# A change to a kernel

A Trainium2 kernel in raw Bass for eight cores. Each change is traced through the code before it is run; then its result is given, and at the end why.

## The inputs

From the reference program:

~~~python
kernel_name = 'mk_cond_resid_d2_seqx_r2_6e4bb0'
_drawn_inputs = setup_inputs
def setup_inputs(seed: int=0):
    np.random.seed(seed)
    _w = jnp.asarray
    def _rec_inputs():
        import jax
        import jax.numpy as jnp
        _rk = jax.random.key(seed)
        x = -1.528e-05 + 0.9999 * jax.random.normal(jax.random.fold_in(_rk, 1), (128, 128, 512), jnp.float32)
        _lenS = 128 - jax.random.randint(jax.random.fold_in(_rk, 7), (128,), 0, max(1, 128 // 4) + 1, jnp.int32)
        _lenS2 = 128 - jax.random.randint(jax.random.fold_in(_rk, 8), (128,), 0, max(1, 128 // 4) + 1, jnp.int32)
        cond_1024 = -0.00608245 + 1.00131 * jax.random.normal(jax.random.fold_in(_rk, 11), (128, 512), jnp.float32)
        return (x, cond_1024)
    x, cond_1024 = _rec_inputs()
    def _L0_cond_setup():
        import jax, jax.numpy as jnp
        import numpy as np
        LATENT = 512
        key = jax.random.key(seed)
        k1, k2, k3, k4 = jax.random.split(key, 4)
        B, T, D = (64, 256, LATENT)
        h_t = jax.random.normal(k1, (B, D), dtype=jnp.float32)
        z = jax.random.normal(k2, (B, T, D), dtype=jnp.float32)
        bound = 1.0 / np.sqrt(2 * D)
        W = jax.random.uniform(k3, (D, 2 * D), minval=-bound, maxval=bound, dtype=jnp.float32)
        b = jax.random.uniform(k4, (D,), minval=-bound, maxval=bound, dtype=jnp.float32)
        alpha = jnp.full((D,), 0.1, dtype=jnp.float32)
        return {'h_t': h_t, 'z': z, 'W': W, 'b': b, 'alpha': alpha}
    _L0_cond_all = _L0_cond_setup()
    _L0_cond_in = {k: v for k, v in _L0_cond_all.items() if k in ('W', 'b', 'alpha')}
    del _L0_cond_all
    def _L1_cond_setup():
        import jax, jax.numpy as jnp
        import numpy as np
        N, T, D, H = (64, 256, 512, 512)
        key = jax.random.key(seed)
        k1, k2, k3, k4 = jax.random.split(key, 4)
        x = jax.random.normal(k1, (N, T, D), dtype=jnp.float32)
        h0 = jax.random.normal(k2, (N, H), dtype=jnp.float32)
        Wx = jax.random.normal(k3, (D, H), dtype=jnp.float32) / jnp.sqrt(jnp.float32(D))
        Wh = jax.random.normal(k4, (H, H), dtype=jnp.float32) / jnp.sqrt(jnp.float32(H))
        b = jnp.zeros((H,), dtype=jnp.float32)
        return {'x': x, 'h0': h0, 'Wx': Wx, 'Wh': Wh, 'b': b}
    _L1_cond_all = _L1_cond_setup()
    _L1_cond_in = {k: v for k, v in _L1_cond_all.items() if k in ('Wx', 'Wh', 'b')}
    del _L1_cond_all
    return {'x': x, 'cond_1024': cond_1024, 'L0_cond_W': _L0_cond_in['W'], 'L0_cond_b': _L0_cond_in['b'], 'L0_cond_alpha': _L0_cond_in['alpha'], 'L1_cond_Wx': _L1_cond_in['Wx'], 'L1_cond_Wh': _L1_cond_in['Wh'], 'L1_cond_b': _L1_cond_in['b']}
def setup_inputs(seed=0):
    import zlib
    import numpy as np
    out = dict(_drawn_inputs(seed))
    spreads = {'L0_cond_alpha': (0.10000000149011612, 0.6), 'L1_cond_b': (0.0, 0.1)}
    factors = {'L0_cond_b': 26.719}
    for name, (base, spread) in spreads.items():
        noise = np.random.default_rng([zlib.crc32(name.encode()), seed]).standard_normal(out[name].shape)
        drawn = base * np.exp(spread * noise) if base else spread * noise
        out[name] = jnp.asarray(drawn.astype(out[name].dtype))
    for name, factor in factors.items():
        out[name] = (out[name] * factor).astype(out[name].dtype)
    return out
~~~

## The kernel

This version passes the check below. Parts that the changes do not touch are left out, as marked.

~~~python
from contextlib import ExitStack
import concourse.bass as bass
from concourse import mybir
F32 = mybir.dt.float32
F16 = mybir.dt.float16
BF16 = mybir.dt.bfloat16
I32 = mybir.dt.int32
ALU = mybir.AluOpType
ACT = mybir.ActivationFunctionType
AXIS = mybir.AxisListType
P = 128
CORES = 8
DMA_INC = 16
WARM = 8
CHUNK = (8, 4)
LAG = 8
PIECE = 2
SLOTS0, SLOTS1 = (0, 1), (2, 3)
MANTISSA, BIAS = 23, 127
ROOT = 64
TOP, MOST = 14, 30
EARLY = 2.0 * BIAS + TOP - ROOT
# ... lines 23 to 34 stand in the diff
BIAS_PARTS = 3
def cond_recurrences(nc, x, small, wz, wh0, wx, wh1, out):
    T, K, B = x.shape[1:]
    N0, N1 = T // CHUNK[0], T // CHUNK[1]
    assert T % CHUNK[0] == 0 and x.shape[0] == P and K == 4 and LAG % 4 == 0
    HALVES = (range(K // 2), range(K // 2, K))
    PEAK = 8
# ... lines 42 to 45 left out
    def nth(layer, step, piece=None):
        earlier = 2 * step if layer == 0 else step + max(0, step - ALONE)
        return earlier + (len(pieces(layer, step)) if piece is None else piece + 1)
    def nth_state(layer, step, piece=None):
# ... lines 50 to 54 left out
    with ExitStack() as ctx:
# ... lines 56 to 63 left out
        x_in = sb("x_in", [P, T, K, B])
# ... lines 65 to 70 left out
        w_raw, w_hi, w_lo = ([[sb(f"{name}_in{la}", [P, K, K * P], dt), sb(f"{name}_rec{la}", [P, K, K * P], dt)]
                              for la in range(2)] for name, dt in (("w", F32), ("w_hi", F16), ("w_lo", F16)))
        w_later = [[w_raw[la][W_IN][:, :, :].bitcast(F16)[:, :, n * K * P:(n + 1) * K * P] for n in range(2)]
                   for la in range(2)]
        ident = sb("ident", [P, P])
        ones_row = sb("ones_row", [1, P])
        ones_wide = sb("ones_wide", [P, P])
# ... lines 78 to 84 stand in the diff
        x_peak, x_top, x_field, x_cap = ([sb(f"{name}{e}", shape, dt) for e in range(2)] for name, shape, dt in (
            ("x_peak", [P, 1], F32), ("x_top", [1, 2], F32), ("x_field", [1, 2], I32), ("x_cap", [1, 2], F32)))
        set_signs = sb("set_signs", [1, 4])
        set_offset = per_layer(sb, "set_offset", [1, 4])
        cap_sums = per_layer(sb, "cap_sums", [1, 2])
        sums, set_exp, set_bits, scales, scale_row = (
# ... lines 91 to 93 left out
        inverse, from_first = sb("inverse", [P, 1]), sb("from_first", [P, 1])
        early_inverse, ratio = per_layer(sb, "early_inverse", [P, 1]), per_layer(sb, "ratio", [P, 1])
# ... lines 96 to 99 left out
        parts = [sb(f"x_parts{la}", [P, 2, 2, CHUNK[la], K, B], F16) for la in range(2)]
# ... lines 101 to 108 left out
        acc0_bank = [[bank(f"acc0_{half}{par}") for par in range(2)] for half in range(2)]
        acc0 = [[a[:, :].rearrange("p (n g t b) -> p n g t b", n=2, g=2, b=B) for a in banks] for banks in acc0_bank]
        acc1_bank = [bank(f"acc1_{par}") for par in range(2)]
# ... lines 112 to 123 stand in the diff
        zeroed, table_loaded, warmed = sem("zeroed"), sem("table_loaded"), sem("warmed")
        ident_zeroed, ident_ready, signs_set = sem("ident_zeroed"), sem("ident_ready"), sem("signs_set")
        small_loaded, rows_zeroed = sem("small_loaded"), sem("rows_zeroed")
        x_loaded = [sem(f"x_loaded{n}") for n in range(len(X_ENDS) - 1)]
        w_loaded = [[[sem(f"w_loaded{la}{which}{n}") for n in range(W_PARTS)] for which in range(2)] for la in range(2)]
        b_step, b_turned, b_made, scale_row_made = sem("b_step"), sem("b_turned"), sem("b_made"), per_layer(sem, "scale_row_made")
        square_part_made = sem("square_part_made")
        square_made, squares_turned, cap_step, early_step, early_sent, early_made = (
            [sem(f"{name}{n}") for n in GROUPS] for name in (
                "square_made", "squares_turned", "cap_step", "early_step", "early_sent", "early_made"))
        offset_made, set_step, set_sent, scales_made = (
            per_layer(sem, n) for n in ("offset_made", "set_step", "set_sent", "scales_made"))
        x_peak_part_made, x_peak_made, x_turned, x_step = (
            sem(n) for n in ("x_peak_part_made", "x_peak_made", "x_turned", "x_step"))
        ratio_step, w_later_made = per_layer(sem, "ratio_step"), per_layer(sem, "w_later_made")
        w_hi_made, w_lo_made = ([[sem(f"{n}{la}{which}") for which in range(2)] for la in range(2)]
                                for n in ("w_hi_made", "w_lo_made"))
        leak_made, from_first_made = sem("leak_made"), sem("from_first_made")
        x_first_hi, x_first_lo = per_layer(sem, "x_first_hi"), sem("x_first_lo")
        x_hi_made, x_lo_made = per_layer(sem, "x_hi_made"), per_layer(sem, "x_lo_made")
        in_done, rec_done, z_step, z_made = (per_layer(sem, n) for n in ("in_done", "rec_done", "z_step", "z_made"))
        gate_cleared, gate_made, x_paired, leaked_made, arg0_made = (
            sem(n) for n in ("gate_cleared", "gate_made", "x_paired", "leaked_made", "arg0_made"))
        hi_made, lo_made, h_made = (per_layer(sem, n) for n in ("hi_made", "lo_made", "h_made"))
        x1_made, out_made, stored = sem("x1_made"), sem("out_made"), sem("stored")
        def w_part(a, n, parts=W_PARTS):
            return a[:, n * K // parts:(n + 1) * K // parts]
        def slots():
            for t in range(T + LAG):
                lots = [], []
                if t % 4 in SLOTS0:
                    c = t // CHUNK[0] + 1
                    g = (t % CHUNK[0]) // 4 * 2 + SLOTS0.index(t % 4)
                    if c < N0:
                        lots = [(0, c, g, HALVES[0])], [(0, c, g, HALVES[1])]
                else:
                    d = t // 4 - 1
# ... lines 161 to 176 stand in the diff
            return slice(n * PIECE, (n + 1) * PIECE), chunk, slice(at, at + PIECE)
        def nth_piece(layer, n):
            return n + 1 - (0 if layer else 2 * CHUNK[0] // PIECE)
# ... lines 180 to 186 stand in the diff
        block = ctx.enter_context(nc.Block())
        @block.sync
        def _(sp):
            def load_w(layer, which, src):
                for n in range(W_PARTS):
                    sp.dma_start(w_part(w_raw[layer][which], n), w_part(src, n)).then_inc(w_loaded[layer][which][n], DMA_INC)
            sp.dma_start(small_in[:, :], small).then_inc(small_loaded, DMA_INC)
# ... lines 194 to 206 left out
        def _(pe):
# ... lines 208 to 211 left out
            def turn_squares(group):
                pe.wait_ge(square_made[group], 1)
                for n in range(GROUP_SIZE[group]):
                    mm = nc.tensor.transpose(top_row[group][:, n], square_sum[group][:, n:n + 1], ident[:, :])
                mm.then_inc(squares_turned[group], 1)
            def spread_early(group):
                pe.wait_ge(early_step[group], 2)
                nc.tensor.matmul(early_spread[group], ones_row[:, :], early_bits[group][:, :].bitcast(F32),
# ... lines 220 to 226 stand in the diff
                                 start=True, stop=True).then_inc(set_sent[layer], 1)
            def turn_bias(layer):
                pe.wait_ge(b_step, 2 * BIAS_PARTS)
                for g in range(K):
                    mm = nc.tensor.transpose(b_turned_rows[layer][:, g * P:(g + 1) * P], b_columns[:, :, layer * K + g],
                                             ident[:, :])
# ... lines 233 to 237 left out
            def product_in(layer, c, g, ks):
                acc, first = acc_of(layer, c, g)
# ... lines 240 to 316 left out
            turn_squares(REC0)
            keep_warm(9)
            turn_x_peak(0)
            keep_warm(4)
# ... lines 321 to 327 stand in the diff
            pe.wait_ge(w_lo_made[0][W_REC], W_PIECES)
            for at, t, u, lots in slots():
                if t is not None:
                    if t == EPOCH:
# ... lines 332 to 334 left out
                if u is not None:
                    if u == 0:
                        pe.wait_ge(w_lo_made[1][W_REC], W_PIECES)
                        pe.wait_ge(scales_made[1], 1)
# ... lines 339 to 342 left out
                    else:
                        pe.wait_ge(hi_made[1], nth_state(1, u - 1))
                        product_lo(1, u, range(K), range(K))
# ... lines 346 to 367 stand in the diff
                nc.scalar.activation(w_part(w_hi[layer][which], n, parts), w_part(w_raw[layer][which], n, parts), ACT.Copy,
                                     scale=scale).then_inc(w_hi_made[layer][which], 1)
            def sum_squares(group, column, n, src):
# ... lines 371 to 388 stand in the diff
                    act.wait_ge(in_done[layer], (chunk - 1) * K)
                if layer:
# ... lines 391 to 399 stand in the diff
            act.wait_ge(zeroed, 1)
            nc.scalar.activation(table_out[:, :], zeros[:, :1], ACT.Sigmoid).then_inc(table_loaded, 1)
            act.wait_ge(rows_zeroed, 2)
# ... lines 403 to 424 stand in the diff
                if t is not None:
                    if t == 0:
                        act.wait_ge(gate_cleared, 2)
                    for n, ks in enumerate(HALVES):
                        act.wait_ge(z_made[0], nth(0, t, n))
                        nc.scalar.activation(gate[n][:, :, :, 1], z[0][:, of(ks), :], ACT.Sigmoid,
                                             scale=unscale[0][epoch_of(t)]).then_inc(gate_made, 1)
                    if t >= 4 and t % 2 == 0:
                        act.wait_ge(x1_made, t // 2 - 1)
                    for n, ks in enumerate(HALVES):
                        act.wait_ge(arg0_made, nth(0, t, n))
                        nc.scalar.activation(h[0][:, t % 4, of(ks), :], arg0[:, of(ks), :, 1],
                                             ACT.Tanh).then_inc(h_made[0], 1)
                    if t < T - 1:
                        for n, ks in enumerate(HALVES):
# ... lines 440 to 461 stand in the diff
                    for n, ks in enumerate(pieces(1, u)):
                        act.wait_ge(z_made[1], nth(1, u, n))
                        nc.scalar.activation(h[1][:, u % 4, of(ks)], z[1][:, of(ks), :], ACT.Tanh,
                                             scale=unscale[1][epoch_of(u)]).then_inc(h_made[1], 1)
                    if u < T - 1:
                        for n, ks in enumerate(pieces(1, u)):
                            act.wait_ge(h_made[1], nth(1, u, n))
                            nc.scalar.activation(h_parts[1][:, of(ks), 0, :], h[1][:, u % 4, of(ks)], ACT.Copy,
                                                 scale=STATE).then_inc(hi_made[1], 1)
        @block.vector
# ... lines 472 to 480 stand in the diff
                if group == FIRST:
                    dve.wait_ge(step, 1)
                    nc.vector.tensor_scalar(top[group][:, COND:], top[group][:, COND:], 1.0, None, ALU.max).then_inc(step, 1)
# ... lines 484 to 493 stand in the diff
                dve.wait_ge(step, 1)
# ... lines 495 to 509 stand in the diff
                dve.wait_ge(early_sent[group], 1)
                nc.vector.tensor_copy(early[group][:, :], early_spread[group]).then_inc(early_made[group], 1)
            def find_x_peak_part(n):
                dve.wait_ge(x_loaded[n if n < EPOCH // PEAK else (n + EPOCH // PEAK) // 2], DMA_INC)
                nc.vector.tensor_reduce(x_peak_parts[:, n:n + 1],
                                        x_in[:, n * PEAK:(n + 1) * PEAK].rearrange("p t k b -> p (t k b)"), AXIS.X, ALU.max,
                                        apply_absolute_value=True).then_inc(x_peak_part_made, 1)
            def find_x_peak(epoch):
# ... lines 518 to 563 stand in the diff
            def split_bias():
                dve.wait_ge(small_loaded, DMA_INC)
# ... lines 566 to 573 left out
            def cut_w(layer, which, n, scale, parts):
                dve.wait_ge(w_hi_made[layer][which], n + 1)
# ... lines 576 to 584 stand in the diff
                                               scales[0][0][:, C_X:C_X + 1], parts[0][:, chunk, 0],
                                               ALU.mult, ALU.subtract).then_inc(x_first_lo, 1)
            def first_state(layer):
                for ks in pieces(layer, -1):
                    nc.vector.tensor_scalar(h_parts[layer][:, of(ks), 0, :], h_init[:, of(ks), :],
                                            early[FIRST][:, COND:COND + 1], None, ALU.mult).then_inc(hi_made[layer], 1)
                for n, ks in enumerate(pieces(layer, -1)):
                    dve.wait_ge(hi_made[layer], nth_state(layer, -1, n))
                    nc.vector.scalar_tensor_tensor(h_parts[layer][:, of(ks), 1, :], h_init[:, of(ks), :],
                                                   early[FIRST][:, COND:COND + 1], h_parts[layer][:, of(ks), 0, :],
                                                   ALU.mult, ALU.subtract).then_inc(lo_made[layer], 1)
            def fill_scale_row(layer, epoch):
                dve.wait_ge(ident_ready, 3)
                nc.vector.tensor_scalar(scale_row[layer][epoch][:, :], ones_wide[:, :],
                                        scales[layer][epoch][:, SCALE:SCALE + 1], None,
                                        ALU.mult).then_inc(scale_row_made[layer], 1)
# ... lines 601 to 624 left out
            def cut_h(layer, step):
                for n, ks in enumerate(pieces(layer, step)):
                    dve.wait_ge(hi_made[layer], nth_state(layer, step, n))
                    nc.vector.scalar_tensor_tensor(h_parts[layer][:, of(ks), 1, :], h[layer][:, step % 4, of(ks), :],
                                                   STATE, h_parts[layer][:, of(ks), 0, :],
                                                   ALU.mult, ALU.subtract).then_inc(lo_made[layer], 1)
            def cut_piece(layer, n):
                steps, chunk, at = piece_steps(layer, n)
                dve.wait_ge(x_hi_made[layer], nth_piece(layer, n))
                nc.vector.scalar_tensor_tensor(parts[layer][:, chunk % 2, 1, at], (x1 if layer else x_in)[:, steps],
                                               scales[layer][epoch_of(steps.start)][:, C_X:C_X + 1],
                                               parts[layer][:, chunk % 2, 0, at],
                                               ALU.mult, ALU.subtract).then_inc(x_lo_made[layer], 1)
            nc.vector.memset(zeros[:, :], 0.0).then_inc(zeroed, 1)
# ... lines 639 to 646 stand in the diff
            take_early(FIRST)
            dve.wait_ge(small_loaded, DMA_INC)
            nc.vector.tensor_scalar(leak[:, :], alpha_in[:, :], -1.0, 1.0, ALU.mult, ALU.add).then_inc(leak_made, 1)
# ... lines 650 to 676 stand in the diff
            dve.wait_ge(from_first_made, 2)
            for at, t, u, lots in slots():
# ... lines 679 to 682 left out
                if t is not None:
                    dve.wait_ge(leaked_made, t + 1)
# ... lines 685 to 706 stand in the diff
                if u is not None:
# ... lines 708 to 743 stand in the diff
        def _(pool):
            def leak_state(step, state):
                nc.gpsimd.tensor_tensor(x_leaked[:, step % 4, :, :, 1], state, leak[:, :].unsqueeze(2).broadcast_to([P, K, B]),
                                        ALU.mult).then_inc(leaked_made, 1)
            def pair_x(step):
                at = step % 4
                nc.gpsimd.tensor_copy(x_leaked[:, at:at + 2, :, :, 0], x_in[:, step:step + 2]).then_inc(x_paired, 1)
            nc.gpsimd.memset(ident[:, :], 0.0).then_inc(ident_zeroed, 1)
# ... lines 752 to 788 left out
    k, rows = d // P, batch // CORES
# ... lines 790 to 809 left out
~~~

## The check

Each version is built for the chip and then run in the instruction-level simulator with its race detector on. The run must end, and the outputs must be finite and agree with the reference within bounds. A version can fail by a data race, a semaphore race, a deadlock, NaN or inf, wrong values, a read of memory that it has not written, or a refusal by the build. The simulator fills memory that was never written with NaN and refuses most reads of bytes that still belong to an earlier tile. The race detector takes semaphore waits and drains, with what follows from them, as order. Queue order serves between TensorE's matmuls and transposes, except in the row-tile case below; on another engine it does not order a compute instruction's write after an earlier compute instruction's read, whatever the distance. It also counts as data races, when nothing orders them, two engines on one PSUM bank and 32-partition quadrant, reads included; two matmuls from different row tiles of one tiling mode into one bank and quadrant; and two Pool instructions in which different Q7 cores both read or both write the same 16 partitions, the cores being counted from each operand's start partition. A wait on an engine's compute instruction covers its earlier compute instructions. Most reads of SBUF or PSUM bytes last written under another tensor's name are refused, padding included.

## Change 1, to the kernel above

~~~diff
--- before.py
+++ after.py
@@ -23,12 +23,14 @@
 STATE = 2.0 ** TOP
 W_PARTS, W_PIECES = 2, 4
 EPOCH, EPOCH_TURN = 40, 18
-SQUARES_REC1, TURN_IN1, TURN_REC1, SPREAD1, ROUND_IN1, ROUND_REC1 = 0, 0, 2, 4, 2, 5
+TURN1, ROUND1, TAKE1 = 0, 3, 4
 PEAKS = (0, 0, 0, 0, 0, 0, 0, 1, 1, 1, 1, 1, 1, 1, 1, 1, 1, 1)
-RESCALE = (22, 30)
-SECOND_FROM = 6
-GROUPS = FIRST, REC0, IN1, REC1 = range(4)
-GROUP_SIZE, SQUARE_PARTS = (2, 1, 1, 1), (2, 2, 2, 4)
+ROUNDS = (0, 0, 0, 2, 1, 2, 1, 2)
+CUTS = ((0, 0), (0, 0), (0, 0), (0, 0), (1, 1), (1, 1), (1, 1), (1, 1))
+RESCALE = (24, 32)
+SECOND_FROM = 5
+GROUPS = FIRST, REC0, SECOND = range(3)
+GROUP_SIZE, SQUARE_PARTS = (2, 1, 2), 2
 W_IN, W_REC = range(2)
 COND = 1
 C_X, C_REC, UNSCALE, SCALE = range(4)
@@ -78,7 +80,7 @@
         squares = sb("squares", [P, K * K * P // 2], BF16)
         square_parts, square_sum, top, field, caps, early_exp, early_bits, early = (
             [sb(f"{name}{n}", [rows, GROUP_SIZE[n], *more], dt) for n in GROUPS]
-            for name, rows, more, dt in (("square_parts", P, (4,), F32), ("square_sum", P, (), F32), ("top", 1, (), F32),
+            for name, rows, more, dt in (("square_parts", P, (SQUARE_PARTS,), F32), ("square_sum", P, (), F32), ("top", 1, (), F32),
                                          ("field", 1, (), I32), ("caps", 1, (), F32), ("early_exp", 1, (), I32),
                                          ("early_bits", 1, (), I32), ("early", P, (), F32)))
         x_peak_parts = sb("x_peak_parts", [P, T // PEAK])
@@ -112,12 +114,11 @@
         acc1 = [a[:, :].rearrange("p (n g t b) -> p n g t b", n=2, g=K, b=B) for a in acc1_bank]
         gate_bank = [bank(f"gate{half}") for half in range(2)]
         gate = [a[:, :2 * K // 2 * B].rearrange("p (k b two) -> p k b two", k=K // 2, two=2) for a in gate_bank]
-        spare = [gate_bank[0], gate_bank[0], acc1_bank[1], acc1_bank[1]]
+        spare = [gate_bank[0], gate_bank[0], acc1_bank[1]]
         top_row = [a[0:1, P:P + GROUP_SIZE[n] * P].rearrange("p (n q) -> p n q", q=P) for n, a in enumerate(spare)]
-        early_spread = {n: spare[n][:, P - 4:P - 4 + GROUP_SIZE[n]] for n in (FIRST, IN1)}
-        late_bank = acc0_bank[1][(EPOCH_TURN // CHUNK[0] + 1) % 2]
-        x_top_row = [a[0:1, P:2 * P] for a in (gate_bank[0], late_bank)]
-        spread = [[a[:, P - 12:P - 8], late_bank[:, P - 12 - 4 * la:P - 8 - 4 * la]]
+        early_spread = {n: spare[n][:, P - 4:P - 4 + GROUP_SIZE[n]] for n in (FIRST, SECOND)}
+        x_top_row = gate_bank[0][0:1, P:2 * P]
+        spread = [[a[:, P - 12:P - 8], gate_bank[0][:, P - 16 - 4 * la:P - 12 - 4 * la]]
                   for la, a in enumerate((gate_bank[0], acc1_bank[1]))]
         b_turned_rows = [a[0:BIAS_PARTS, :] for a in gate_bank]
         warm_out = gate_bank[1][:, :]
@@ -161,16 +162,18 @@
                     if 0 < d < N1:
                         g = 2 * SLOTS1.index(t % 4)
                         lots = [(1, d, g, range(K))], [(1, d, g + 1, range(K))]
-                if t == SECOND_FROM + 1:
+                if t == SECOND_FROM + 2:
                     lots = [(1, 0, 0, range(K))], [(1, 0, 1, range(K))]
                 if t == LAG:
                     lots = [(1, 0, 2, range(K)), (1, 0, 3, range(K)), *lots[0]], lots[1]
                 yield t, (t if t < T else None), (t - LAG if t >= LAG else None), lots
         def pieces_of(at):
-            second = [(1, n) for n in range((SECOND_FROM - 1) // 2)] if at == SECOND_FROM else []
             if at % 2 == 0:
                 chunk = at // CHUNK[0] + 2
-                return second + ([(0, chunk * CHUNK[0] // PIECE + at % CHUNK[0] // PIECE)] if chunk < N0 else [])
+                first = [(0, chunk * CHUNK[0] // PIECE + at % CHUNK[0] // PIECE)] if chunk < N0 else []
+                return first + ([(1, 1)] if at == SECOND_FROM + 1 else [])
+            if at == SECOND_FROM:
+                return [(1, 0)]
             return [(1, (at - 3) // 2)] if SECOND_FROM < at <= T + 1 else []
         def piece_steps(layer, n):
             chunk, at = divmod(n * PIECE, CHUNK[layer])
@@ -180,7 +183,11 @@
         def epoch_of(step):
             return int(step >= EPOCH)
         def squares_before(group):
-            return sum(GROUP_SIZE[n] * SQUARE_PARTS[n] for n in range(group))
+            return SQUARE_PARTS * sum(GROUP_SIZE[:group])
+        def second_pieces(counts, at):
+            return range(sum(counts[:at]), sum(counts[:at + 1]))
+        def second_scale(which):
+            return scales[1][0][:, C_REC:C_REC + 1] if which else early[SECOND][:, W_IN:W_IN + 1]
         def peaks_of(at):
             first = EPOCH // PEAK + sum(PEAKS[:at])
             return range(first, first + PEAKS[at]) if at < len(PEAKS) else ()
@@ -220,7 +227,7 @@
                                  start=True, stop=True).then_inc(early_sent[group], 1)
             def turn_x_peak(epoch):
                 pe.wait_ge(x_peak_made, epoch + 1)
-                nc.tensor.transpose(x_top_row[epoch], x_peak[epoch][:, :], ident[:, :]).then_inc(x_turned, 1)
+                nc.tensor.transpose(x_top_row, x_peak[epoch][:, :], ident[:, :]).then_inc(x_turned, 1)
             def spread_set(layer, epoch):
                 pe.wait_ge(set_step[layer], 4 * (epoch + 1))
                 nc.tensor.matmul(spread[layer][epoch], ones_row[:, :], set_bits[layer][epoch][:, :].bitcast(F32),
@@ -321,7 +328,7 @@
             spread_set(0, 0)
             keep_warm(5)
             pe.wait_ge(scale_row_made[0], 1)
-            pe.wait_ge(w_lo_made[0][W_IN], W_PARTS)
+            pe.wait_ge(w_lo_made[0][W_IN], W_PIECES)
             pe.wait_ge(x_first_lo, 1)
             for g in range(K):
                 product_in(0, 0, g, range(K))
@@ -346,22 +353,19 @@
                         pe.wait_ge(lo_made[1], nth_state(1, u - 1))
                         product_hi(1, u, range(K), range(K)).then_inc(rec_done[1], 1)
                 input_products(lots[1])
-                if at == TURN_IN1:
-                    turn_squares(IN1)
-                if at == TURN_IN1 + 1:
-                    spread_early(IN1)
-                if at == TURN_REC1:
-                    turn_squares(REC1)
-                if at == SPREAD1:
+                if at == TURN1:
+                    turn_squares(SECOND)
+                if at == TURN1 + 2:
+                    spread_early(SECOND)
+                if at == TURN1 + 3:
                     spread_set(1, 0)
-                if at == EPOCH_TURN - 1:
+                if at == EPOCH_TURN:
+                    pe.wait_ge(arg0_made, nth(0, t, 0))
                     turn_x_peak(1)
-                if at == EPOCH_TURN:
+                if at == EPOCH_TURN + 3:
+                    pe.wait_ge(arg0_made, nth(0, t, 0))
                     for layer in range(2):
                         spread_set(layer, 1)
-                if at == EPOCH_TURN + 1:
-                    for layer in range(2):
-                        pe.wait_ge(scales_made[layer], 2)
         @block.scalar
         def _(act):
             def round_w(layer, which, n, scale, parts):
@@ -371,18 +375,17 @@
                 size = 1
                 for d in src.shape[1:]:
                     size *= d
-                number = squares_before(group) + column * SQUARE_PARTS[group] + n
+                number = squares_before(group) + column * SQUARE_PARTS + n
                 if number:
                     act.wait_ge(square_part_made, number)
                 nc.scalar.activation(squares[:, :size].rearrange("p (k n) -> p k n", k=src.shape[1]), src, ACT.Square,
                                      accum_out=square_parts[group][:, column, n:n + 1]).then_inc(square_part_made, 1)
-            def sum_weight_squares(group, layer, which, n):
-                parts = SQUARE_PARTS[group]
-                act.wait_ge(w_loaded[layer][which][n * W_PARTS // parts], DMA_INC)
-                sum_squares(group, 0, n, w_part(w_raw[layer][which], n, parts))
+            def sum_weight_squares(group, column, layer, which, n):
+                act.wait_ge(w_loaded[layer][which][n * W_PARTS // SQUARE_PARTS], DMA_INC)
+                sum_squares(group, column, n, w_part(w_raw[layer][which], n, SQUARE_PARTS))
             def round_first(chunk):
                 nc.scalar.activation(parts[0][:, chunk, 0], x_in[:, chunk * CHUNK[0]:(chunk + 1) * CHUNK[0]], ACT.Copy,
-                                     scale=c_x[0][0]).then_inc(x_first_hi[chunk], 1)
+                                     scale=scales[0][0][:, C_X:C_X + 1]).then_inc(x_first_hi[chunk], 1)
             def round_piece(layer, n):
                 steps, chunk, at = piece_steps(layer, n)
                 if at.start == 0 and chunk >= 2:
@@ -391,9 +394,10 @@
                     act.wait_ge(x1_made, n + 1)
                 nc.scalar.activation(parts[layer][:, chunk % 2, 0, at], (x1 if layer else x_in)[:, steps], ACT.Copy,
                                      scale=c_x[layer][epoch_of(steps.start)]).then_inc(x_hi_made[layer], 1)
-            def load_scales(layer, epoch):
+            def load_x_scale(layer, epoch):
                 act.wait_ge(scales_made[layer], epoch + 1)
                 act.reg_load(c_x[layer][epoch], scales[layer][epoch][0:1, C_X:C_X + 1].bitcast(I32))
+            def load_unscale(layer, epoch):
                 act.reg_load(unscale[layer][epoch], scales[layer][epoch][0:1, UNSCALE:UNSCALE + 1].bitcast(I32))
             c_x, unscale = ([[act.alloc_register(f"{name}{layer}{epoch}") for epoch in range(2)] for layer in range(2)]
                             for name in ("c_x", "unscale"))
@@ -403,22 +407,29 @@
             for layer in range(2):
                 act.wait_ge(b_turned, layer + 1)
                 nc.scalar.activation(b_stat[layer][:BIAS_PARTS, :], b_turned_rows[layer], ACT.Copy).then_inc(b_made, 1)
-            for n in range(SQUARE_PARTS[FIRST]):
-                sum_weight_squares(FIRST, 0, W_IN, n)
+            for n in range(SQUARE_PARTS):
+                sum_weight_squares(FIRST, W_IN, 0, W_IN, n)
             act.wait_ge(small_loaded, DMA_INC)
-            for n in range(SQUARE_PARTS[FIRST]):
+            for n in range(SQUARE_PARTS):
                 sum_squares(FIRST, COND, n, h_init[:, of(HALVES[n])])
-            sum_weight_squares(REC0, 0, W_REC, 0)
+            sum_weight_squares(REC0, 0, 0, W_REC, 0)
             act.wait_ge(early_made[FIRST], 1)
-            round_w(0, W_IN, 0, early[FIRST][:, W_IN:W_IN + 1], W_PARTS)
-            sum_weight_squares(REC0, 0, W_REC, 1)
-            round_w(0, W_IN, 1, early[FIRST][:, W_IN:W_IN + 1], W_PARTS)
-            sum_weight_squares(IN1, 1, W_IN, 0)
-            load_scales(0, 0)
+            for n in range(2):
+                round_w(0, W_IN, n, early[FIRST][:, W_IN:W_IN + 1], W_PIECES)
+            sum_weight_squares(REC0, 0, 0, W_REC, 1)
+            for n in range(2, W_PIECES):
+                round_w(0, W_IN, n, early[FIRST][:, W_IN:W_IN + 1], W_PIECES)
+            sum_weight_squares(SECOND, W_IN, 1, W_IN, 0)
+            sum_weight_squares(SECOND, W_IN, 1, W_IN, 1)
+            act.wait_ge(scales_made[0], 1)
+            round_first(0)
             for n in range(W_PIECES):
                 round_w(0, W_REC, n, scales[0][0][:, C_REC:C_REC + 1], W_PIECES)
             round_first(1)
-            sum_weight_squares(IN1, 1, W_IN, 1)
+            load_x_scale(0, 0)
+            load_unscale(0, 0)
+            for n in range(SQUARE_PARTS):
+                sum_weight_squares(SECOND, W_REC, 1, W_REC, n)
             for at, t, u, lots in slots():
                 for piece in pieces_of(at):
                     round_piece(*piece)
@@ -440,22 +451,22 @@
                             act.wait_ge(h_made[0], nth(0, t, n))
                             nc.scalar.activation(h_parts[0][:, of(ks), 0, :], h[0][:, t % 4, of(ks), :], ACT.Copy,
                                                  scale=STATE).then_inc(hi_made[0], 1)
-                if SQUARES_REC1 <= at < SQUARES_REC1 + 2:
-                    for n in range(2):
-                        sum_weight_squares(REC1, 1, W_REC, 2 * (at - SQUARES_REC1) + n)
-                if at == ROUND_IN1:
-                    act.wait_ge(early_made[IN1], 1)
-                if ROUND_IN1 <= at < ROUND_IN1 + 2:
-                    for n in range(2):
-                        round_w(1, W_IN, 2 * (at - ROUND_IN1) + n, early[IN1][:, 0:1], W_PIECES)
-                if at == ROUND_REC1:
-                    load_scales(1, 0)
-                if ROUND_REC1 <= at < ROUND_REC1 + 2:
-                    for n in range(2):
-                        round_w(1, W_REC, 2 * (at - ROUND_REC1) + n, scales[1][0][:, C_REC:C_REC + 1], W_PIECES)
-                if at == EPOCH_TURN + 1:
-                    for layer in range(2):
-                        load_scales(layer, 1)
+                if at == TAKE1:
+                    load_x_scale(1, 0)
+                    load_unscale(1, 0)
+                for n in second_pieces(ROUNDS, at):
+                    which, piece = divmod(n, W_PIECES)
+                    if piece == 0:
+                        act.wait_ge(scales_made[1] if which else early_made[SECOND], 1)
+                    round_w(1, which, piece, second_scale(which), W_PIECES)
+                if at == EPOCH_TURN + 4:
+                    load_x_scale(0, 1)
+                if at == EPOCH_TURN + 5:
+                    load_unscale(0, 1)
+                if at == EPOCH_TURN + 6:
+                    load_x_scale(1, 1)
+                if at == EPOCH_TURN + 7:
+                    load_unscale(1, 1)
                 if u is not None:
                     if u >= 4 and u % 2 == 0:
                         act.wait_ge(out_made, u // 2 - 1)
@@ -472,9 +483,9 @@
         def _(dve):
             def sum_parts_of_squares(group):
                 dve.wait_ge(square_part_made, squares_before(group + 1))
-                nc.vector.tensor_reduce(square_sum[group][:, :], square_parts[group][:, :, :SQUARE_PARTS[group]], AXIS.X,
+                nc.vector.tensor_reduce(square_sum[group][:, :], square_parts[group][:, :, :], AXIS.X,
                                         ALU.add).then_inc(square_made[group], 1)
-            def find_caps(group):
+            def find_tops(group):
                 step = cap_step[group]
                 dve.wait_ge(squares_turned[group], 1)
                 nc.vector.tensor_reduce(top[group][:, :], top_row[group], AXIS.X, ALU.max).then_inc(step, 1)
@@ -484,10 +495,12 @@
                 dve.wait_ge(step, 2 if group == FIRST else 1)
                 nc.vector.tensor_scalar(field[group][:, :], top[group][:, :].bitcast(I32), MANTISSA + 1, None,
                                         ALU.logical_shift_right).then_inc(step, 1)
-                dve.wait_ge(step, 3 if group == FIRST else 2)
+            def find_caps(group):
+                step, done = cap_step[group], 3 if group == FIRST else 2
+                dve.wait_ge(step, done)
                 nc.vector.tensor_scalar(caps[group][:, :], field[group][:, :], EARLY - BIAS - MOST,
                                         -1.0, ALU.max, ALU.mult).then_inc(step, 1)
-                dve.wait_ge(step, 4 if group == FIRST else 3)
+                dve.wait_ge(step, done + 1)
             def find_early(group):
                 step = early_step[group]
                 nc.vector.tensor_scalar(early_exp[group][:, :], caps[group][:, :], EARLY, None, ALU.add).then_inc(step, 1)
@@ -495,15 +508,13 @@
                 nc.vector.tensor_scalar(early_bits[group][:, :], early_exp[group][:, :], MANTISSA, None,
                                         ALU.logical_shift_left).then_inc(step, 1)
             def add_input_cap(layer):
-                cap = caps[IN1 if layer else FIRST][:, W_IN:W_IN + 1]
-                for column, value in ((UNSCALE, 3.0 * BIAS), (SCALE, -1.0 * BIAS), (C_REC, -1.0 * (BIAS + TOP))):
-                    nc.vector.memset(set_offset[layer][:, column:column + 1], value).then_inc(offset_made[layer], 1)
+                cap = caps[SECOND if layer else FIRST][:, W_IN:W_IN + 1]
                 nc.vector.tensor_scalar(set_offset[layer][:, C_X:C_X + 1], cap, -1.0, -EARLY, ALU.mult,
                                         ALU.add).then_inc(offset_made[layer], 1)
                 nc.vector.tensor_scalar(cap_sums[layer][:, 1:2], cap, EARLY + 2.0 * BIAS + TOP, None,
                                         ALU.add).then_inc(offset_made[layer], 1)
             def add_state_cap(layer):
-                cap = caps[REC1 if layer else REC0][:, 0:1]
+                cap = caps[SECOND][:, W_REC:W_REC + 1] if layer else caps[REC0][:, 0:1]
                 nc.vector.tensor_scalar(cap_sums[layer][:, 0:1], cap, EARLY + BIAS + TOP, None,
                                         ALU.add).then_inc(offset_made[layer], 1)
             def take_early(group):
@@ -518,46 +529,57 @@
                 parts = T // PEAK if epoch else EPOCH // PEAK
                 dve.wait_ge(x_peak_part_made, parts)
                 nc.vector.tensor_reduce(x_peak[epoch][:, :], x_peak_parts[:, :parts], AXIS.X, ALU.max).then_inc(x_peak_made, 1)
+            def find_x_top(epoch):
+                done = 4 * epoch
+                dve.wait_ge(x_turned, epoch + 1)
+                nc.vector.tensor_reduce(x_top[epoch][:, 0:1], x_top_row, AXIS.X, ALU.max).then_inc(x_step, 1)
+                dve.wait_ge(x_step, done + 1)
+                nc.vector.tensor_scalar(x_top[epoch][:, 1:2], x_top[epoch][:, 0:1], 1.0, None, ALU.add).then_inc(x_step, 1)
             def find_x_cap(epoch):
                 done = 4 * epoch
-                dve.wait_ge(x_turned, epoch + 1)
-                nc.vector.tensor_reduce(x_top[epoch][:, 0:1], x_top_row[epoch], AXIS.X, ALU.max).then_inc(x_step, 1)
-                dve.wait_ge(x_step, done + 1)
-                nc.vector.tensor_scalar(x_top[epoch][:, 1:2], x_top[epoch][:, 0:1], 1.0, None, ALU.add).then_inc(x_step, 1)
                 dve.wait_ge(x_step, done + 2)
                 nc.vector.tensor_scalar(x_field[epoch][:, :], x_top[epoch][:, :].bitcast(I32), MANTISSA, None,
                                         ALU.logical_shift_right).then_inc(x_step, 1)
                 dve.wait_ge(x_step, done + 3)
                 nc.vector.tensor_scalar(x_cap[epoch][:, :], x_field[epoch][:, :], float(BIAS + TOP - MOST),
                                         -1.0, ALU.max, ALU.mult).then_inc(x_step, 1)
-            def find_scales(layer, epoch):
-                step, done = set_step[layer], 4 * epoch
-                dve.wait_ge(offset_made[layer], 6)
+            def sum_caps(epoch, layers):
+                done = 4 * epoch
                 dve.wait_ge(x_step, 4 * (epoch + 1))
-                nc.vector.tensor_tensor(sums[layer][epoch][:, 0:1], cap_sums[layer][:, 1:2], x_cap[epoch][:, layer:layer + 1],
-                                        ALU.add).then_inc(step, 1)
-                dve.wait_ge(step, done + 1)
-                nc.vector.tensor_tensor(sums[layer][epoch][:, 1:2], sums[layer][epoch][:, 0:1], cap_sums[layer][:, 0:1],
-                                        ALU.min).then_inc(step, 1)
-                dve.wait_ge(step, done + 2)
+                for layer in layers:
+                    dve.wait_ge(offset_made[layer], 6)
+                    nc.vector.tensor_tensor(sums[layer][epoch][:, 0:1], cap_sums[layer][:, 1:2],
+                                            x_cap[epoch][:, layer:layer + 1], ALU.add).then_inc(set_step[layer], 1)
+                for layer in layers:
+                    dve.wait_ge(set_step[layer], done + 1)
+                    nc.vector.tensor_tensor(sums[layer][epoch][:, 1:2], sums[layer][epoch][:, 0:1], cap_sums[layer][:, 0:1],
+                                            ALU.min).then_inc(set_step[layer], 1)
+            def find_scales(epoch, layers):
+                done = 4 * epoch
                 dve.wait_ge(signs_set, 2)
-                nc.vector.scalar_tensor_tensor(set_exp[layer][epoch][:, :], set_signs[:, :], sums[layer][epoch][:, 1:2],
-                                               set_offset[layer][:, :], ALU.mult, ALU.add).then_inc(step, 1)
-                dve.wait_ge(step, done + 3)
-                nc.vector.tensor_scalar(set_bits[layer][epoch][:, :], set_exp[layer][epoch][:, :], MANTISSA, None,
-                                        ALU.logical_shift_left).then_inc(step, 1)
+                for layer in layers:
+                    dve.wait_ge(set_step[layer], done + 2)
+                    nc.vector.scalar_tensor_tensor(set_exp[layer][epoch][:, :], set_signs[:, :], sums[layer][epoch][:, 1:2],
+                                                   set_offset[layer][:, :], ALU.mult, ALU.add).then_inc(set_step[layer], 1)
+                for layer in layers:
+                    dve.wait_ge(set_step[layer], done + 3)
+                    nc.vector.tensor_scalar(set_bits[layer][epoch][:, :], set_exp[layer][epoch][:, :], MANTISSA, None,
+                                            ALU.logical_shift_left).then_inc(set_step[layer], 1)
             def take_scales(layer, epoch):
                 dve.wait_ge(set_sent[layer], epoch + 1)
                 nc.vector.tensor_copy(scales[layer][epoch][:, :], spread[layer][epoch]).then_inc(scales_made[layer], 1)
-            def find_ratio(layer):
-                dve.wait_ge(scales_made[layer], 2)
-                nc.vector.reciprocal(early_inverse[layer][:, :], scales[layer][0][:, C_REC:C_REC + 1]).then_inc(ratio_step[layer], 1)
-                dve.wait_ge(ratio_step[layer], 1)
-                nc.vector.tensor_tensor(ratio[layer][:, :], early_inverse[layer][:, :], scales[layer][1][:, C_REC:C_REC + 1],
-                                        ALU.mult).then_inc(ratio_step[layer], 1)
+            def find_ratios():
+                for layer in range(2):
+                    dve.wait_ge(scales_made[layer], 2)
+                    nc.vector.reciprocal(early_inverse[layer][:, :],
+                                         scales[layer][0][:, C_REC:C_REC + 1]).then_inc(ratio_step[layer], 1)
+                for layer in range(2):
+                    dve.wait_ge(ratio_step[layer], 1)
+                    nc.vector.tensor_tensor(ratio[layer][:, :], early_inverse[layer][:, :], scales[layer][1][:, C_REC:C_REC + 1],
+                                            ALU.mult).then_inc(ratio_step[layer], 1)
             def rescale_w(layer, n):
                 dve.wait_ge(ratio_step[layer], 2)
-                dve.wait_ge(w_lo_made[layer][W_IN], W_PIECES if layer else W_PARTS)
+                dve.wait_ge(w_lo_made[layer][W_IN], W_PIECES)
                 dve.wait_ge(w_lo_made[layer][W_REC], W_PIECES)
                 nc.vector.tensor_scalar(w_part(w_later[layer][n // 2], n % 2), w_part((w_hi, w_lo)[n // 2][layer][W_REC], n % 2),
                                         ratio[layer][:, :], None, ALU.mult).then_inc(w_later_made[layer], 1)
@@ -576,9 +598,11 @@
                 nc.vector.scalar_tensor_tensor(w_part(w_lo[layer][which], n, parts), w_part(w_raw[layer][which], n, parts),
                                                scale, w_part(w_hi[layer][which], n, parts), ALU.mult,
                                                ALU.subtract).then_inc(w_lo_made[layer][which], 1)
-            def round_first(chunk):
-                nc.vector.tensor_scalar(parts[0][:, chunk, 0], x_in[:, chunk * CHUNK[0]:(chunk + 1) * CHUNK[0]],
-                                        scales[0][0][:, C_X:C_X + 1], None, ALU.mult).then_inc(x_first_hi[chunk], 1)
+            def cut_second(at, place):
+                if at < len(CUTS):
+                    first = sum(sum(cuts) for cuts in CUTS[:at]) + sum(CUTS[at][:place])
+                    for n in range(first, first + CUTS[at][place]):
+                        cut_w(1, n // W_PIECES, n % W_PIECES, second_scale(n // W_PIECES), W_PIECES)
             def cut_first(chunk):
                 dve.wait_ge(x_first_hi[chunk], 1)
                 nc.vector.scalar_tensor_tensor(parts[0][:, chunk, 1], x_in[:, chunk * CHUNK[0]:(chunk + 1) * CHUNK[0]],
@@ -639,8 +663,12 @@
             nc.vector.memset(set_signs[:, :], 1.0).then_inc(signs_set, 1)
             dve.wait_ge(signs_set, 1)
             nc.vector.memset(set_signs[:, UNSCALE:UNSCALE + 1], -1.0).then_inc(signs_set, 1)
+            for layer in range(2):
+                for column, value in ((UNSCALE, 3.0 * BIAS), (SCALE, -1.0 * BIAS), (C_REC, -1.0 * (BIAS + TOP))):
+                    nc.vector.memset(set_offset[layer][:, column:column + 1], value).then_inc(offset_made[layer], 1)
             split_bias()
             sum_parts_of_squares(FIRST)
+            find_tops(FIRST)
             find_caps(FIRST)
             find_early(FIRST)
             add_input_cap(0)
@@ -650,27 +678,31 @@
             dve.wait_ge(early_made[FIRST], 1)
             nc.vector.reciprocal(inverse[:, :], early[FIRST][:, COND:COND + 1]).then_inc(from_first_made, 1)
             first_state(0)
+            dve.wait_ge(from_first_made, 1)
+            nc.vector.tensor_scalar(from_first[:, :], inverse[:, :], STATE, None, ALU.mult).then_inc(from_first_made, 1)
+            find_x_peak_part(0)
+            cut_w(0, W_IN, 0, early[FIRST][:, W_IN:W_IN + 1], W_PIECES)
             sum_parts_of_squares(REC0)
-            cut_w(0, W_IN, 0, early[FIRST][:, W_IN:W_IN + 1], W_PARTS)
+            find_x_peak_part(1)
+            cut_w(0, W_IN, 1, early[FIRST][:, W_IN:W_IN + 1], W_PIECES)
+            find_tops(REC0)
             find_caps(REC0)
             add_state_cap(0)
-            for n in range(EPOCH // PEAK):
+            cut_w(0, W_IN, 2, early[FIRST][:, W_IN:W_IN + 1], W_PIECES)
+            for n in range(2, EPOCH // PEAK):
                 find_x_peak_part(n)
-                if n == 1:
-                    cut_w(0, W_IN, 1, early[FIRST][:, W_IN:W_IN + 1], W_PARTS)
             find_x_peak(0)
+            find_x_top(0)
             find_x_cap(0)
-            find_scales(0, 0)
-            dve.wait_ge(from_first_made, 1)
-            nc.vector.tensor_scalar(from_first[:, :], inverse[:, :], STATE, None, ALU.mult).then_inc(from_first_made, 1)
+            sum_caps(0, (0,))
+            find_scales(0, (0,))
+            cut_w(0, W_IN, 3, early[FIRST][:, W_IN:W_IN + 1], W_PIECES)
             take_scales(0, 0)
             dve.wait_ge(scales_made[0], 1)
-            round_first(0)
+            fill_scale_row(0, 0)
             cut_first(0)
-            fill_scale_row(0, 0)
             for n in range(W_PIECES):
                 cut_w(0, W_REC, n, scales[0][0][:, C_REC:C_REC + 1], W_PIECES)
-            cut_first(1)
             dve.wait_ge(warmed, 4)
             for half in range(2):
                 nc.vector.memset(gate[half], 0.0).then_inc(gate_cleared, 1)
@@ -685,22 +717,36 @@
                     dve.wait_ge(x_paired, t // 2 + 1)
                     for n in range(2):
                         gate_input(t, n)
-                if at == 2:
+                if at == 0:
+                    cut_first(1)
+                if at == TURN1:
+                    sum_parts_of_squares(SECOND)
+                if at == TURN1 + 1:
+                    find_tops(SECOND)
+                if at == TURN1 + 2:
+                    find_early(SECOND)
                     add_input_cap(1)
-                if at == 3:
-                    cut_w(1, W_IN, 0, early[IN1][:, 0:1], W_PIECES)
-                    find_caps(REC1)
                     add_state_cap(1)
-                if at == 4:
-                    cut_w(1, W_IN, 2, early[IN1][:, 0:1], W_PIECES)
-                if at == 5:
-                    first_state(1)
-                if at in (6, 7):
-                    cut_w(1, W_REC, 2 * (at - 6), scales[1][0][:, C_REC:C_REC + 1], W_PIECES)
+                if at == TURN1 + 3:
+                    find_scales(0, (1,))
+                if at == TAKE1:
+                    take_scales(1, 0)
+                    dve.wait_ge(scales_made[1], 1)
+                    fill_scale_row(1, 0)
+                cut_second(at, 0)
                 for n in peaks_of(at):
                     find_x_peak_part(n)
-                if at == EPOCH_TURN - 1:
+                if at == EPOCH_TURN:
                     find_x_peak(1)
+                if at == EPOCH_TURN + 1:
+                    find_x_top(1)
+                if at == EPOCH_TURN + 2:
+                    sum_caps(1, range(2))
+                if at == EPOCH_TURN + 4:
+                    for layer in range(2):
+                        take_scales(layer, 1)
+                if at == EPOCH_TURN + 5:
+                    fill_scale_row(0, 1)
                 for layer in range(2):
                     if 0 <= at - RESCALE[layer] < 4:
                         rescale_w(layer, at - RESCALE[layer])
@@ -708,36 +754,22 @@
                     sum_parts(1, u)
                 if t is not None and t < T - 1:
                     cut_h(0, t)
-                if at == 0:
-                    sum_parts_of_squares(IN1)
-                if at == 1:
-                    find_caps(IN1)
-                    find_early(IN1)
-                if at == 2:
-                    take_early(IN1)
-                    sum_parts_of_squares(REC1)
-                if at == 3:
-                    cut_w(1, W_IN, 1, early[IN1][:, 0:1], W_PIECES)
-                if at == 4:
-                    cut_w(1, W_IN, 3, early[IN1][:, 0:1], W_PIECES)
-                    find_scales(1, 0)
-                if at == 5:
-                    take_scales(1, 0)
-                    dve.wait_ge(scales_made[1], 1)
-                    fill_scale_row(1, 0)
-                if at in (6, 7):
-                    cut_w(1, W_REC, 2 * (at - 6) + 1, scales[1][0][:, C_REC:C_REC + 1], W_PIECES)
-                if at == EPOCH_TURN:
+                if at == TURN1 + 1:
+                    find_caps(SECOND)
+                if at == TURN1 + 2:
+                    sum_caps(0, (1,))
+                if at == TURN1 + 3:
+                    take_early(SECOND)
+                    first_state(1)
+                cut_second(at, 1)
+                if at == EPOCH_TURN + 1:
                     find_x_cap(1)
-                    for layer in range(2):
-                        find_scales(layer, 1)
-                if at == EPOCH_TURN + 1:
-                    for layer in range(2):
-                        take_scales(layer, 1)
-                if EPOCH_TURN + 2 <= at < EPOCH_TURN + 4:
-                    layer = at - EPOCH_TURN - 2
-                    find_ratio(layer)
-                    fill_scale_row(layer, 1)
+                if at == EPOCH_TURN + 2:
+                    find_scales(1, range(2))
+                if at == EPOCH_TURN + 4:
+                    find_ratios()
+                if at == EPOCH_TURN + 5:
+                    fill_scale_row(1, 1)
                 for piece in pieces_of(at):
                     cut_piece(*piece)
         @block.gpsimd
~~~

### Trace

1. Hunks in order.
- Constants: groups become FIRST, REC0, SECOND; EPOCH_TURN stays 18; TURN1=0, ROUND1=3, TAKE1=4; ROUNDS, CUTS and RESCALE are new.
- `square_parts`: width is now SQUARE_PARTS=2.
- PSUM: `spare[SECOND]` is `acc1_bank[1]`; `x_top_row` and the epoch-1 spreads move to `gate_bank[0]`.
- `slots`/`pieces_of`: layer 1's first products move to t=7, and its pieces 0 and 1 to at=5 and 6.
- Helpers: `squares_before`, `second_pieces`, `second_scale`.
- PE: one `x_top_row`; the W_IN wait becomes 4; the turns and spreads for layer 1 and for the epoch are rescheduled, with `arg0_made` waits.
- ACT: squares, rounding and register loads rescheduled; `round_first(0)` moves here.
- DVE helpers: `find_tops`/`find_caps` and `find_x_top`/`find_x_cap` are split; `sum_caps`, `find_scales`, `find_ratios` and `cut_second` change.
- DVE start-up and loop: reordered.

2. Square counts. `squares_before` gives 0, 4, 6, and 10 for group 3. ACT emits 4 parts for FIRST, 2 for REC0, 2 for SECOND W_IN and 2 for SECOND W_REC, the last before its loop. DVE at at=0 waits `square_part_made` 10, which ACT reaches without needing that iteration. This count closes.

3. Offsets. `offset_made` per layer gets three memsets, two increments from `add_input_cap` and one from `add_state_cap`: 6. `sum_caps` waits for 6. `set_step` runs 1,2 (`sum_caps`) and 3,4 (`find_scales`), then 5 to 8 in epoch 1; the waits `done + 1`, `+ 2`, `+ 3` match. `x_step` runs 1,2 in `find_x_top` and 3,4 in `find_x_cap`, then 5 to 8. These close.

4. Rounding and cutting of layer 1. ROUNDS gives pieces 0,1 at at=3; 2 at 4; 3,4 at 5; 5 at 6; 6,7 at 7. CUTS cuts 0,1 at 4; 2,3 at 5; 4,5 at 6; 6,7 at 7. Does DVE wait on an ACT piece that waits on later DVE work? The tightest is piece 6, cut in the middle of at=7. ACT rounds it after its step 7, which needs `z_made` and `arg0_made`, both given before the middle section. At at=3 ACT waits `early_made[SECOND]` only after it has issued `hi_made` for step 3, which is what DVE's `cut_h(0, 3)` needs before `take_early`. No cycle appears. Piece (1,0) at at=5 uses `c_x[1][0]`, loaded at at=4.

5. Epoch 1 in `gate_bank[0]`. Columns: gate 0..63, spreads 108..115, top row 128..255 on partition 0; no overlap. For bank sharing, PE at 18 runs `pe.wait_ge(arg0_made, nth(0, t, 0))` = 37, so the half-0 gate work of step 18 is done. The next sigmoid into that bank waits `z_made[0]` of step 19, whose recurrent products PE issues after the transpose. The Trainium skill's TensorE page says matmuls start and complete in program order, so that increment covers the transpose. DVE's `find_x_top(1)` at 19 precedes the DVE work of step 20 that releases the next sigmoid. PE's next write there is at 21, behind `set_step` 8. At 22 `take_scales` follows the gate work of step 22, so both spreads are complete. The bodies of `sum_parts` and `gate_input` are left out; their visible waits and semaphores fit this reading.

6. Start-up in `gate_bank[0]`. `turn_squares(REC0)` waits `square_made[REC0]`, issued by DVE after `take_early(FIRST)`. `turn_x_peak(0)` waits `x_peak_made`, after `find_tops(REC0)`. `spread_set(0, 0)` waits `set_step[0]` 4, after `find_x_top(0)`. All ordered.

7. Layer 1 in `acc1_bank[1]`. Four accesses share it:
- at=0, PE `turn_squares(SECOND)` writes columns 128..383 on partition 0;
- at=1, DVE `find_tops(SECOND)` reads them;
- at=2, PE `spread_early(SECOND)` writes columns 124..125 after `early_step` 2, which follows `find_tops`;
- at=3, PE `spread_set(1, 0)` writes columns 116..119 on all 128 partitions, since `spread[1][0]` is `a[:, P - 12:P - 8]` with `a = acc1_bank[1]`.
The reader of the early spread is `nc.vector.tensor_copy(early[group][:, :], early_spread[group])` in `take_early(SECOND)`, now at at=3 too. Is that read ordered with the at=3 write?

8. DVE's order at at=3: the gate work; `if at == TURN1 + 3: find_scales(0, (1,))`, which raises `set_step[1]` from 2 to 4; `cut_h(0, 3)`; then `take_early(SECOND)` and `first_state(1)`. PE at at=3 finishes the products of step 3, has empty lots (t%4=3 gives d=-1, and t is neither 7 nor 8), and runs `spread_set(1, 0)` after `pe.wait_ge(set_step[layer], 4 * (epoch + 1))` = 4. That value exists before DVE reaches the copy, so PE's wait does not cover the copy.

9. Could the opposite order hold, the write before the read? `take_early` waits `early_sent[SECOND]` 1, given at at=2. `cut_h(0, 3)` waits `hi_made[0]` of step 3, which descends from PE products issued before `spread_set(1, 0)`. Neither covers the spread. So a PE write and a DVE read touch `acc1_bank[1]` in all four quadrants with nothing between them. The different columns do not help: the PSUM page of the Trainium skill says any two engines on one bank × quadrant collide even on disjoint columns. In the old code `take_early(IN1)` was at at=2, and `find_scales(1, 0)` at the end of at=4, so the set step itself came after the copy.

10. Remaining places. `take_scales(1, 0)` at at=4 reads after `set_sent[1]` 1. Layer 1's products write `acc1_bank[1]` only from t=8. `c_x[0][1]` is loaded at 22 and first used for step 40, whose piece comes at at=24. `find_ratios` waits `scales_made` 2 in each layer, and RESCALE begins at 24. No earlier fault shows.

11. Forecast: the one finding is the unordered pair on `acc1_bank[1]` at at=3, `spread_set(1, 0)` on PE against `take_early(SECOND)` on DVE. No semaphore orders it on any schedule, so the detector should report a PSUM bank race, counted as a data race. Values, deadlock and build show nothing that would come first.

Verdict before the run: it fails with a data race (chance of passing: 4 in 100).

### Result

The version failed with a data race.

~~~text
PsumBankConflict: PSUM bank conflict (core 0): DVE READ(acc1_1) and the earlier PE WRITE(acc1_1) both use PSUM bank 5, partitions 0-31, and nothing orders them: the earlier instruction is PE instruction #221 and engine DVE is only synchronized with PE instructions through #220.
Prior Instruction I-369 :  PE Matmult wait:S[set_step1]>=4 out=[dt.float32@acc1_1_set+116:[[512, 128], [1, 4]]] in=[dt.float32@set_bits10_set:[[4, 1], [1, 4]], dt.float32@ones_row_set:[[128, 1], [1, 128]]] start_tensor_calc=True stop_tensor_calc=True tile_size=(32, 128) tile_position=(0, 0)  update:S[set_sent1]++1
Current Instruction I-13899 : DVE TensorCopy wait:S[early_sent2]>=1 out=[dt.float32@early2_set:[[2, 128], [1, 2]]] in=[dt.float32@acc1_1_set+124:[[512, 128], [1, 2]]]  update:S[early_made2]++1
~~~

## Trying a fix

Steps 7 to 9 of the trace found this fault: `DVE READ(acc1_1)` is the `early2` copy, and PE #221 is the `set_step1` matmul, while DVE is synchronized only through #220. A repair can order copy before matmul; a wait for `early_made[SECOND]` does so without reordering DVE.

~~~diff
--- before.py
+++ after.py
@@ -359,4 +359,5 @@
                     spread_early(SECOND)
                 if at == TURN1 + 3:
+                    pe.wait_ge(early_made[SECOND], 1)
                     spread_set(1, 0)
                 if at == EPOCH_TURN:
~~~

The wait puts the DVE copy before the PE write in `acc1_bank[1]`. Its new risk is a cycle, but `take_early(SECOND)` needs only the PE send of at=2 and, through `cut_h(0, 3)`, products of step 3 that PE has already issued. `take_scales(1, 0)` comes later, at at=4. The counts do not change. A later race around the epoch turn or in left-out lines remains possible, though the visible waits there close. Chance of passing: 86 in 100.

The patched version passed the check.

The run confirms that the wait orders the copy in `take_early(SECOND)` before the spread in the simulator, with no deadlock; the patched version was not run on a chip. The patch cures the fault and keeps the order of instructions on each engine. The spread can no longer precede the copy, and PE's instructions behind it wait for the copy too. "needs only" is too strong: `dve.wait_ge(leaked_made, t + 1)` also needs Pool. Running `find_scales(0, (1,))` after the copy would also order the two, since the spread waits for `set_step[1]` 4.

## Why change 1 failed

The deciding rule is in the check above and in the Trainium skill's PSUM page: two engines may not use one bank and 32-partition quadrant at once, even at disjoint columns. Before the change, DVE raised the count that releases the spread only after its copy, so the spread's own wait covered that read. A chip would be harmed whenever the two overlap in time: the PSUM page gives error 1004 and mostly wrong data for the reader. How often they would overlap was not run.

The trace in hindsight. The forecast was right. Steps 7 to 9 decided it, and their ordering argument holds. Only the count in step 7 is wrong: "Four accesses share it" leaves out the copy in `take_early(SECOND)`, which the step itself names next, and the read in `take_scales(1, 0)` at at=4. Step 1 is false in three details that do not touch the verdict. Layer 1's first products do not move to t=7, since the old `SECOND_FROM + 1` and the new `SECOND_FROM + 2` are both 7. Its piece 1 stays at at=6, where the old code rounded pieces 0 and 1 together, and only piece 0 moves, to at=5. `RESCALE` is not new: its values change from (22, 30) to (24, 32). The patched version keeps the `gate_bank[0]` plan of step 5 and the layer 1 cuts of step 4 unchanged, so their doubts are settled for the simulator. Step 5 leaned on the left-out bodies of `sum_parts` and `gate_input`, as it says.

To carry over. When a change moves a PSUM access past the instructions whose semaphore releases another engine's access to the same bank and 32-partition quadrant, check that some wait still orders the two, even if the columns are disjoint.
